# A change to a kernel

A Trainium2 kernel in raw Bass. Each change is traced through the code before it is run; then its result is given, and at the end why.

## The inputs

From the reference program:

~~~python
kernel_name = 'mk_pixart_seq_d1_seqx_r4_915f68'
~~~

The reference program's inputs, by name, type and shape:

~~~text
x: float32 [4, 512, 256]
cond_1024: float32 [4, 256]
ctx_768: float32 [4, 512, 192]
L0_xcond_ln1_w: float32 [256]
L0_xcond_ln1_b: float32 [256]
L0_xcond_g1_w: float32 [256, 256]
L0_xcond_g1_b: float32 [256]
L0_xcond_b1_w: float32 [256, 256]
L0_xcond_b1_b: float32 [256]
L0_xcond_ln2_w: float32 [256]
L0_xcond_ln2_b: float32 [256]
L0_xcond_g2_w: float32 [256, 256]
L0_xcond_g2_b: float32 [256]
L0_xcond_b2_w: float32 [256, 256]
L0_xcond_b2_b: float32 [256]
L0_xcond_sa_wq: float32 [256, 1024]
L0_xcond_sa_wkv: float32 [256, 2048]
L0_xcond_sa_wo: float32 [1024, 256]
L0_xcond_sa_bo: float32 [256]
L0_xcond_ca_lnc_w: float32 [192]
L0_xcond_ca_lnc_b: float32 [192]
L0_xcond_ca_wq: float32 [256, 1024]
L0_xcond_ca_wkv: float32 [192, 2048]
L0_xcond_ca_wo: float32 [1024, 256]
L0_xcond_ca_bo: float32 [256]
L0_xcond_ff_w1: float32 [256, 1024]
L0_xcond_ff_b1: float32 [1024]
L0_xcond_ff_w2: float32 [1024, 256]
L0_xcond_ff_b2: float32 [256]
~~~

## The kernel

This version passes the check below.

~~~python
import concourse.bass as bass
from concourse import mybir
from contextlib import ExitStack
F32 = mybir.dt.float32
F32R = mybir.dt.float32r
ALU = mybir.AluOpType
ACT = mybir.ActivationFunctionType
AX = mybir.AxisListType
NB = 4
N = 512
TT = N // 128
D = 256
KT = D // 128
DC = 192
CK = DC // KT
DH = 64
H = 16
NP = H // 2
FF = 4 * D
FT = FF // 128
EPS = 1e-5
QKV = 3 * 128
WQKV = KT * QKV
WPACK = WQKV + D
PAIRS = 2 * NP * NB
QUADS = PAIRS // 2
FIRST = -4
JOBS = 2 * QUADS
SCALE = DH ** -0.5
LOADS = (5, 7)
def build(nc, x_d, ctx_d, pack_d, cond_d, ada_d, cols_d, ctxln_d, rows_d, w1_d, w2_d, rope_d, out_d):
    stack = ExitStack()
    with stack:
        attention_only = ExitStack()
        def sb(name, shape, dt=F32, where=stack):
            return where.enter_context(nc.sbuf_tensor(name, shape, dt))
        def sem(name):
            return stack.enter_context(nc.semaphore(name))
        x = sb("x", [128, NB, TT, D])
        xn_hi = sb("xn_hi", [128, NB, KT, N], F32R)
        xn_lo = sb("xn_lo", [128, NB, KT, N], F32R)
        ident = sb("ident", [128, 128])
        zero = sb("zero", [128, 1])
        cols = sb("cols", [128, 8 * KT + FT])
        cond = sb("cond", [128, KT, NB])
        ada_scale = sb("ada_scale", [128, 2, KT, NB])
        ada_shift = sb("ada_shift", [128, 2, KT, NB])
        ada_g1 = sb("ada_g1", [128, 2, KT, NB])
        ada_gb = sb("ada_gb", [128, 2, KT, NB])
        bias_rows = sb("bias_rows", [128, 3, D])
        stats = sb("stats", [128, TT, 6])
        mean_var = sb("mean_var", [128, TT, 2])
        rstd = sb("rstd", [128, TT])
        var_eps = sb("var_eps", [128, TT])
        newton = sb("newton", [128, TT])
        centre = sb("centre", [128, TT])
        z = sb("z", [128, TT, D])
        def asb(name, shape, dt=F32):
            return sb(name, shape, dt, attention_only)
        ctx_hi = asb("ctx_hi", [128, NB, KT, N], F32R)
        ctx_lo = asb("ctx_lo", [128, NB, KT, N], F32R)
        w_raw = asb("w_raw", [128, 4, 2 * D])
        tmp = asb("tmp", [128, 2, 2, N])
        lo = asb("lo", [128, 4, 2, N], F32R)
        hi = asb("hi", [128, 2, 2, N], F32R)
        w_hi = asb("w_hi", [128, 4, 2 * D], F32R)
        w_lo = asb("w_lo", [128, 4, 2 * D], F32R)
        rope = asb("rope", [128, 2, N])
        eo = asb("eo", [128, 2, N])
        v = asb("v", [128, 2, TT, D])
        probs = asb("probs", [128, TT, 2, N])
        acc = asb("acc", [128, 2, 2, N])
        neg_max = asb("neg_max", [128, 2, 2, TT])
        max_rows = asb("max_rows", [128, N], F32R)
        pick = asb("pick", [128, 128], F32R)
        ones = asb("ones", [128, DH])
        av = asb("av", [128, N])
        inv = asb("inv", [128, N])
        o_hi = asb("o_hi", [128, 2, N], F32R)
        o_lo = asb("o_lo", [128, 2, N], F32R)
        ctx_in = asb("ctx_in", [128, TT, DC])
        ctx_ln = asb("ctx_ln", [CK, 2, KT])
        attention_only.close()
        w1_hi = sb("w1_hi", [128, KT, FF], F32R)
        w1_lo = sb("w1_lo", [128, KT, FF], F32R)
        w2_hi = sb("w2_hi", [128, FT, D], F32R)
        w2_lo = sb("w2_lo", [128, FT, D], F32R)
        w1_raw = sb("w1_raw", [128, KT, FF])
        w2_raw = sb("w2_raw", [128, FT, D])
        hid = sb("hid", [128, 4, N])
        hid_hi = sb("hid_hi", [128, 4, N], F32R)
        hid_lo = sb("hid_lo", [128, 4, N], F32R)
        ada_w = probs[:, 0:2, :, :].rearrange("p m k d -> p (m k d)")\
            .rearrange("p (m k d) -> p m k d", m=4, k=KT)
        rope_rows = acc[:, 0, 0, 0:2 * TT * 32].rearrange("p (s t f) -> p s t f", s=2, t=TT)
        y = z.rearrange("p t d -> p (t d)").rearrange("p (r n) -> p r n", r=2)
        raw_qk = lo.bitcast(F32)
        ps = stack.enter_context(nc.psum_tensor("ps", [128, 8, N], F32))
        def sum_ps(g):
            return ps[:, 6 if g == PAIRS - 1 else 0, :]
        av_ps = ps[:, 1, :]
        job_ps = (ps[:, 3, :], ps[:, 4, :])
        side_ps = (ps[:, 5, :], ps[:, 6, :])
        last_ps = (ps[:, 7, :], ps[:, 6, :])
        def ln_ps(n, r):
            return ps[:, (6 if n >= LAST - 1 else 1, 7)[r], :]
        def score_ps(i):
            return ps[:, 2 * (i % 2):2 * (i % 2) + 2, :]
        def peak_ps(i):
            return ps[:, 4 + 2 * (i % 2):6 + 2 * (i % 2), :]
        ada_in = sem("ada_in")
        ada2_in = sem("ada2_in")
        cols_in = sem("cols_in")
        rope_in = sem("rope_in")
        rows_in = sem("rows_in")
        x_in = [sem(f"x_in{b}") for b in range(NB)]
        ctx_loaded = sem("ctx_loaded")
        const_ready = sem("const_ready")
        ada_mm = sem("ada_mm")
        ada_step = sem("ada_step")
        rope_wide = sem("rope_wide")
        rope_turned = sem("rope_turned")
        rope_kept = sem("rope_kept")
        ln_step = sem("ln_step")
        ln_guess = sem("ln_guess")
        ln_newton = sem("ln_newton")
        ln_rows = sem("ln_rows")
        ln_turned = sem("ln_turned")
        ln_scaled = sem("ln_scaled")
        ln_split = sem("ln_split")
        biased = sem("biased")
        w_loaded = sem("w_loaded")
        w_high = sem("w_high")
        w_split = sem("w_split")
        projected = sem("projected")
        roped = sem("roped")
        rotated = sem("rotated")
        landed = sem("landed")
        qk_high = sem("qk_high")
        qk_low = sem("qk_low")
        peaked = sem("peaked")
        maxed = sem("maxed")
        max_landed = sem("max_landed")
        v_projected = sem("v_projected")
        v_kept = sem("v_kept")
        scored = sem("scored")
        exped = sem("exped")
        added = sem("added")
        averaged = sem("averaged")
        av_kept = sem("av_kept")
        summed = sem("summed")
        logged = sem("logged")
        guessed = sem("guessed")
        corrected = sem("corrected")
        inverted = sem("inverted")
        o_ready = sem("o_ready")
        o_high = sem("o_high")
        o_low = sem("o_low")
        o_projected = sem("o_projected")
        o_added = sem("o_added")
        ffw_loaded = sem("ffw_loaded")
        ffw2_loaded = sem("ffw2_loaded")
        ffw_high = sem("ffw_high")
        ffw_split = sem("ffw_split")
        hid_mm = sem("hid_mm")
        hid_ready = sem("hid_ready")
        hid_rounded = sem("hid_rounded")
        hid_split = sem("hid_split")
        y_step = sem("y_step")
        y_added = sem("y_added")
        stored = sem("stored")
        X, C = 0, 1
        order = [(X, b, 0) for b in range(NB)]
        order += [(C, b, 0) for b in range(NB)]
        order += [(X, b, 0) for b in range(NB)]
        order += [(X, b, 1) for b in range(NB)]
        LAST = len(order) - 1
        def norm_of(kind, sublayer, b):
            return NB + b if kind == C else (b, 2 * NB + b, 3 * NB + b)[sublayer]
        norm_at = {n: (2 * n - 5, 2 * n - 5, 2 * n - 5, True) for n in range(1, NB)}
        for b in range(NB):
            norm_at[norm_of(C, 0, b)] = (5 + 4 * b, 6 + 4 * b, 7 + 4 * b, False)
            p = QUADS - 5 + 2 * b
            norm_at[norm_of(X, 1, b)] = (p, p, p, True)
        norm_at[norm_of(X, 2, 0)] = (PAIRS - 5, PAIRS - 4, PAIRS - 3, False)
        norm_at[norm_of(X, 2, 1)] = (PAIRS - 3, PAIRS - 2, PAIRS - 1, False)
        norm_at[norm_of(X, 2, 2)] = (PAIRS - 1, None, None, False)
        stats_in = {at[0]: n for n, at in norm_at.items()}
        rows_in_period = {at[1]: n for n, at in norm_at.items()}
        turned_in = {at[2]: n for n, at in norm_at.items()}
        low_in = {at[2] + 1: n for n, at in norm_at.items() if at[2]}
        STATS = 2 * TT + 1
        STEPS = 6
        ADA_STEPS = 4 * KT
        split_in = {8 * w + dp: (w + 1, m) for w in range(NP - 1) for m, dp in enumerate((3, 4, 6, 9))}
        def source(n):
            kind, b, _ = order[n]
            return (x[:, b, :, :], 128) if kind == X else (ctx_in[:, :, :], CK)
        def quad(u):
            w, b = divmod(u, NB)
            return w, b, w // (NP // 2)
        def is_pair(g):
            return 0 <= g < PAIRS
        def is_quad(u):
            return 0 <= u < QUADS
        def is_job(j):
            return 0 <= j < JOBS
        def loads_until(w):
            return 16 * sum(LOADS[i // (NP // 2)] for i in range(w + 1))
        def refine_rstd(eng, n):
            eng.wait_ge(ln_guess, 2 * n + 2)
            eng.tensor_tensor(newton[:, :], rstd[:, :], rstd[:, :], ALU.mult).then_inc(ln_newton, 1)
            eng.wait_ge(ln_newton, STEPS * n + 1)
            eng.tensor_tensor(newton[:, :], newton[:, :], var_eps[:, :], ALU.mult).then_inc(ln_newton, 1)
            eng.wait_ge(ln_newton, STEPS * n + 2)
            eng.tensor_scalar(newton[:, :], newton[:, :], -0.5, 1.5, ALU.mult, ALU.add).then_inc(ln_newton, 1)
            eng.wait_ge(ln_newton, STEPS * n + 3)
            eng.tensor_tensor(rstd[:, :], newton[:, :], rstd[:, :], ALU.mult).then_inc(ln_newton, 1)
            eng.wait_ge(ln_newton, STEPS * n + 4)
            eng.tensor_tensor(newton[:, :], mean_var[:, :, 0], rstd[:, :], ALU.mult).then_inc(ln_newton, 1)
            eng.wait_ge(ln_newton, STEPS * n + 5)
            eng.tensor_scalar(centre[:, :], newton[:, :], -1.0, None, ALU.mult).then_inc(ln_newton, 1)
        def norm_split(eng, n, r):
            kind, b, _ = order[n]
            rows = source(n)[1]
            high, low = (xn_hi, xn_lo) if kind == X else (ctx_hi, ctx_lo)
            eng.wait_ge(ln_scaled, 2 * n + r + 1)
            eng.tensor_tensor(low[0:rows, b, r, :], y[0:rows, r, :], high[0:rows, b, r, :], ALU.subtract)\
               .then_inc(ln_split, 1)
        block = stack.enter_context(nc.Block())
        @block.sync
        def _(sp):
            def load_weights(w):
                raw = w_raw.rearrange("p m (k a c) -> p m k a c", k=KT, a=2)
                for a in range(2):
                    pack = pack_d[2 * w + a]
                    if w < NP // 2:
                        for kt in range(KT):
                            sp.dma_start(raw[:, 0:3, kt, a, :],
                                         pack[:, kt * QKV:(kt + 1) * QKV].rearrange("p (m c) -> p m c", m=3))\
                              .then_inc(w_loaded, 16)
                    else:
                        sp.dma_start(raw[:, 0, :, a, :], pack[:, 0:KT * 128].rearrange("p (k c) -> p k c", k=KT))\
                          .then_inc(w_loaded, 16)
                        for kt in range(KT):
                            at = KT * 128 + kt * 256
                            sp.dma_start(raw[0:CK, 1:3, kt, a, :],
                                         pack[0:CK, at:at + 256].rearrange("p (m c) -> p m c", m=2))\
                              .then_inc(w_loaded, 16)
                sp.dma_start(w_raw[:, 3, :].rearrange("p (a c) -> p a c", a=2),
                             pack_d[2 * w:2 * w + 2, :, WQKV:WPACK].rearrange("a p c -> p a c"))\
                  .then_inc(w_loaded, 16)
            def load_ctx(b):
                sp.dma_start(ctx_in[:, :, :], ctx_d[b].rearrange("(t p) d -> p t d", p=128)).then_inc(ctx_loaded, 16)
            def land(j):
                u, k = divmod(j, 2)
                sp.wait_ge(rotated, 2 * j + 1)
                for a in range(2):
                    g = 2 * u + a
                    if g >= 4:
                        sp.wait_ge(scored, 4 * (g - 4) + 4)
                    for e in range(2):
                        if a == 0 and e == 1:
                            sp.wait_ge(rotated, 2 * j + 2)
                        for h in range(2):
                            rows = DH * h + 32 * e
                            at = 32 * (2 * a + h)
                            sp.dma_start(raw_qk[rows:rows + 32, g % 4, k, :], eo[at:at + 32, e, :])\
                              .then_inc(landed, 16)
            def land_max(g):
                sp.wait_ge(maxed, 4 * g + 4)
                if g == 0:
                    sp.wait_ge(const_ready, 6)
                else:
                    sp.wait_ge(scored, 4 * (g - 1) + 4)
                for h in range(2):
                    sp.dma_start(max_rows[DH * h:DH * h + 1, :].bitcast(F32), neg_max[:, g % 2, h, :])\
                      .then_inc(max_landed, 16)
            sp.dma_start(x[:, 0, :, :], x_d[0].rearrange("(t p) d -> p t d", p=128)).then_inc(x_in[0], 16)
            load_weights(0)
            for b in range(1, NB):
                sp.dma_start(x[:, b, :, :], x_d[b].rearrange("(t p) d -> p t d", p=128)).then_inc(x_in[b], 16)
            load_ctx(0)
            for p in range(FIRST, PAIRS):
                if is_pair(p + 1):
                    land_max(p + 1)
                if is_job(p + 4):
                    land(p + 4)
                if p % 8 == 1 and p // 8 < NP - 1:
                    w = p // 8
                    sp.wait_ge(w_split, 4 * w + 4)
                    load_weights(w + 1)
                n = rows_in_period.get(p)
                if n is not None and order[n][0] == C and order[n][1] + 1 < NB:
                    sp.wait_ge(ln_rows, TT * (n + 1))
                    load_ctx(order[n][1] + 1)
                if p == PAIRS - 6:
                    sp.wait_ge(w_split, 4 * NP)
                    sp.dma_start(w1_raw[:, :, :], w1_d).then_inc(ffw_loaded, 16)
            sp.wait_ge(rotated, 2 * JOBS)
            sp.dma_start(w2_raw[:, :, :], w2_d).then_inc(ffw2_loaded, 16)
            for b in range(NB):
                sp.wait_ge(y_added, b + 1)
                sp.dma_start(out_d[b].rearrange("(t p) d -> p t d", p=128), x[:, b, :, :]).then_inc(stored, 16)
            sp.wait_ge(stored, 16 * NB)
        @block.gpsimd
        def _(pool):
            pool.memset(ident[:, :], 0.0).then_inc(const_ready, 1)
            pool.memset(zero[:, :], 0.0).then_inc(const_ready, 1)
            pool.memset(pick[:, :].bitcast(F32), 1.0).then_inc(const_ready, 1)
            pool.memset(max_rows[:, :].bitcast(F32), 0.0).then_inc(const_ready, 1)
            pool.memset(ones[:, :], 1.0).then_inc(const_ready, 1)
            pool.wait_ge(const_ready, 5)
            pool.affine_select(out=ident[:, :], in_=ident[:, :], compare_op=ALU.not_equal, fill=1.0,
                               base=0, pattern=[[-1, 128]], channel_multiplier=1).then_inc(const_ready, 1)
            def add_probs(g, i):
                if i == 1:
                    pool.wait_ge(exped, 4 * g + 2)
                    if g > 1:
                        pool.wait_ge(summed, g - 1)
                    elif g == 0:
                        pool.wait_ge(rope_wide, 2)
                    pool.tensor_tensor(acc[:, g % 2, :, :], probs[:, 0, :, :], probs[:, 1, :, :], ALU.add)\
                        .then_inc(added, 1)
                else:
                    pool.wait_ge(exped, 4 * g + i + 1)
                    pool.wait_ge(added, 3 * g + i - 1)
                    pool.tensor_tensor(acc[:, g % 2, :, :], acc[:, g % 2, :, :], probs[:, i, :, :], ALU.add).then_inc(added, 1)
            def rotate(j):
                pool.wait_ge(roped, 2 * j + 2)
                if j > 0:
                    pool.wait_ge(landed, 128 * j)
                else:
                    pool.wait_ge(rope_turned, 1)
                pool.tensor_tensor(eo[:, 0, :], tmp[:, 0, 0, :], tmp[:, 1, 1, :], ALU.subtract).then_inc(rotated, 1)
                pool.tensor_tensor(eo[:, 1, :], tmp[:, 0, 1, :], tmp[:, 1, 0, :], ALU.add).then_inc(rotated, 1)
            def add_bias(n):
                b = order[n][1]
                sublayer = sum(1 for kind, _, _ in order[:n] if kind == X) // NB
                pool.wait_ge(ln_rows, TT * (n + 1))
                pool.tensor_tensor(x[:, b, :, :], x[:, b, :, :],
                                   bias_rows[:, sublayer, :].unsqueeze(1).broadcast_to([128, TT, D]),
                                   ALU.add).then_inc(biased, 1)
            def period(p):
                if p in low_in:
                    norm_split(pool, low_in[p], 0)
                    norm_split(pool, low_in[p], 1)
                if is_pair(p):
                    add_probs(p, 1)
                    add_probs(p, 2)
                n = stats_in.get(p)
                if n is not None and norm_at[n][3]:
                    refine_rstd(pool, n)
                if is_pair(p):
                    add_probs(p, 3)
                if n is not None and not norm_at[n][3]:
                    refine_rstd(pool, n)
                if is_job(p + 4):
                    rotate(p + 4)
                n = rows_in_period.get(p)
                if n is not None and order[n][0] == X:
                    add_bias(n)
            pool.wait_ge(rows_in, 16)
            add_bias(0)
            for p in range(FIRST, PAIRS):
                period(p)
            norm_split(pool, LAST - 2, 0)
            norm_split(pool, LAST - 2, 1)
            for n in (LAST - 1, LAST):
                norm_split(pool, n, 0)
                norm_split(pool, n, 1)
                add_bias(n)
        @block.scalar
        def _(act):
            act.preload_act_table_set("natural_log_exp_and_others")
            act.dma_start(cond[:, :, :], cond_d).then_inc(ada_in, 16)
            act.dma_start(ada_w[:, 0:2, :, :], ada_d[:, 0:2]).then_inc(ada_in, 16)
            act.dma_start(cols[:, :], cols_d).then_inc(cols_in, 16)
            act.dma_start(rope_rows[:, 0, :, :], rope_d[:, 0, :, 2, 0:32]).then_inc(rope_in, 16)
            act.dma_start(rope_rows[:, 1, :, :], rope_d[:, 1, :, 2, 32:64]).then_inc(rope_in, 16)
            act.dma_start(ada_w[:, 2:4, :, :], ada_d[:, 2:4]).then_inc(ada2_in, 16)
            act.dma_start(ctx_ln[:, :, :], ctxln_d).then_inc(cols_in, 16)
            act.dma_start(bias_rows[:, :, :], rows_d.partition_broadcast(128)).then_inc(rows_in, 16)
            def guess_rstd(n):
                act.wait_ge(ln_step, STATS * (n + 1))
                act.activation(rstd[:, :], var_eps[:, :], ACT.Ln).then_inc(ln_guess, 1)
                act.wait_ge(ln_guess, 2 * n + 1)
                act.activation(rstd[:, :], rstd[:, :], ACT.Exp, scale=-0.5).then_inc(ln_guess, 1)
            def norm_rows(n):
                src, rows = source(n)
                act.wait_ge(ln_newton, STEPS * (n + 1))
                if n > 0:
                    act.wait_ge(ln_split, 2 * n)
                for tt in range(TT):
                    act.activation(z[:, tt, 0:KT * rows], src[:, tt, :], ACT.Identity, bias=centre[:, tt:tt + 1],
                                   scale=rstd[:, tt:tt + 1]).then_inc(ln_rows, 1)
            def norm(n, r):
                kind, b, ada = order[n]
                rows = source(n)[1]
                act.wait_ge(ln_turned, 2 * n + 2)
                if kind == X:
                    scale, shift = ada_scale[:, ada, r, b:b + 1], ada_shift[:, ada, r, b:b + 1]
                else:
                    scale, shift = ctx_ln[:, 0, r:r + 1], ctx_ln[:, 1, r:r + 1]
                high = (xn_hi if kind == X else ctx_hi)[0:rows, b, r, :]
                turned_rows = ln_ps(n, r)[0:rows, :]
                act.activation(y[0:rows, r, :], turned_rows, ACT.Identity, bias=shift, scale=scale)
                act.activation(high, turned_rows, ACT.Identity, bias=shift, scale=scale).then_inc(ln_scaled, 1)
            def split_weights(w, m):
                act.wait_ge(w_loaded, loads_until(w))
                if w > 0:
                    last = NB * w - 1
                    if m == 0:
                        act.wait_ge(projected, 4 * last + 2)
                    elif m == 1:
                        act.wait_ge(projected, 4 * last + 4)
                    elif m == 2:
                        act.wait_ge(v_projected, 2 * last + 2)
                    else:
                        act.wait_ge(o_projected, 2 * last + 2)
                if m < 2:
                    for kt in range(KT):
                        c = slice(kt * D, (kt + 1) * D)
                        copied = act.copy(w_hi[:, m, c].rearrange("p (e a f) -> p e a f", e=2, a=4),
                                          w_raw[:, m, c].rearrange("p (a e f) -> p e a f", e=2, a=4))
                    copied.then_inc(w_high, 1)
                else:
                    act.copy(w_hi[:, m, :], w_raw[:, m, :]).then_inc(w_high, 1)
            def exp(g, i):
                act.wait_ge(scored, 4 * g + i + 1)
                if g > 0:
                    act.wait_ge(averaged, 4 * (g - 1) + i + 1)
                    act.wait_ge(added, 3 * (g - 1) + max(i, 1))
                act.activation(probs[:, i, :, :], score_ps(i), ACT.Exp, scale=SCALE).then_inc(exped, 1)
            def guess_inverse(g):
                act.wait_ge(summed, g + 1)
                if g > 0:
                    act.wait_ge(inverted, g)
                act.activation(inv[:, :], sum_ps(g), ACT.Ln).then_inc(logged, 1)
                act.wait_ge(logged, g + 1)
                act.activation(inv[:, :], inv[:, :], ACT.Exp, scale=-1.0).then_inc(guessed, 1)
            def high_qk(g):
                act.wait_ge(landed, 128 * (2 * (g // 2) + 2))
                if g >= 2:
                    act.wait_ge(scored, 4 * (g - 2) + 4)
                act.copy(hi[:, g % 2, :, :], raw_qk[:, g % 4, :, :]).then_inc(qk_high, 1)
            def keep_av(g):
                act.wait_ge(averaged, 4 * g + 4)
                if g > 0:
                    act.wait_ge(o_ready, g)
                act.copy(av[:, :], av_ps).then_inc(av_kept, 1)
            def high_o(g):
                act.wait_ge(o_ready, g + 1)
                if g >= 2:
                    act.wait_ge(o_projected, 2 * (g // 2))
                act.copy(o_hi[:, g % 2, :], sum_ps(g)).then_inc(o_high, 1)
            def keep_v(u, r):
                act.wait_ge(v_projected, 2 * u + r + 1)
                if u >= 2:
                    act.wait_ge(averaged, 4 * (2 * u - 3) + 4)
                act.copy(v[:, u % 2, 2 * r:2 * r + 2, :],
                         side_ps[r].rearrange("p (t d) -> p t d", t=2)).then_inc(v_kept, 1)
            def split_ffw(m, c):
                cut = slice(c * N, (c + 1) * N)
                if m == 0:
                    act.wait_ge(v_projected, 2 * QUADS)
                    act.wait_ge(ffw_loaded, 16)
                    high, raw = w1_hi.rearrange("p k f -> p (k f)"), w1_raw.rearrange("p k f -> p (k f)")
                else:
                    act.wait_ge(ffw2_loaded, 16)
                    high, raw = w2_hi.rearrange("p k f -> p (k f)"), w2_raw.rearrange("p k f -> p (k f)")
                act.copy(high[:, cut], raw[:, cut]).then_inc(ffw_high, 1)
            def period(p):
                u = p // 2
                if is_pair(p):
                    for i in range(TT):
                        exp(p, i)
                if is_pair(p - 1):
                    guess_inverse(p - 1)
                if is_pair(p + 2):
                    high_qk(p + 2)
                n = stats_in.get(p)
                at_once = n is not None and norm_at[n][3]
                if at_once:
                    guess_rstd(n)
                    norm_rows(n)
                if is_pair(p - 1):
                    high_o(p - 1)
                if is_pair(p):
                    keep_av(p)
                if n is not None and not at_once:
                    guess_rstd(n)
                keeps_v = p % 2 == 1 and is_quad(u + 1)
                for r in range(2):
                    if p in turned_in:
                        norm(turned_in[p], r)
                    if keeps_v:
                        keep_v(u + 1, r)
                n = rows_in_period.get(p)
                if n is not None and not norm_at[n][3]:
                    norm_rows(n)
                if p in split_in:
                    split_weights(*split_in[p])
                if p in (PAIRS - 2, PAIRS - 1):
                    for c in range(4):
                        split_ffw(p - PAIRS + 2, c)
            split_weights(0, 0)
            act.wait_ge(rope_in, 32)
            for s in range(2):
                act.copy(eo[:, s, :].rearrange("p (t h f) -> p t h f", t=TT, h=4),
                         rope_rows[:, s, :, :].unsqueeze(2).broadcast_to([128, TT, 4, 32])).then_inc(rope_wide, 1)
            act.wait_ge(rope_turned, 1)
            act.copy(rope[:, :, :], ps[:, 1:3, :]).then_inc(rope_kept, 1)
            split_weights(0, 1)
            guess_rstd(0)
            norm_rows(0)
            act.wait_ge(cols_in, 32)
            act.wait_ge(ada_step, ADA_STEPS)
            norm(0, 0)
            norm(0, 1)
            split_weights(0, 2)
            split_weights(0, 3)
            act.wait_ge(ada_step, 2 * ADA_STEPS)
            for p in range(FIRST, PAIRS):
                period(p)
            def gelu(b, f):
                act.wait_ge(hid_mm, 8 * b + f + 1)
                if f >= 4:
                    act.wait_ge(hid_split, 8 * b + f - 3)
                act.activation(hid[:, f % 4, :], ps[:, (f + 2) % 4, :], ACT.Gelu,
                               bias=cols[:, 8 * KT + f:8 * KT + f + 1]).then_inc(hid_ready, 1)
            norm_rows(LAST - 1)
            gelu(0, 0)
            gelu(0, 1)
            gelu(0, 2)
            act.preload_act_table_set("natural_log_exp_and_others")
            guess_inverse(PAIRS - 1)
            gelu(0, 3)
            high_o(PAIRS - 1)
            gelu(0, 4)
            gelu(0, 5)
            norm(LAST - 1, 0)
            norm(LAST - 1, 1)
            gelu(0, 6)
            gelu(0, 7)
            act.preload_act_table_set("natural_log_exp_and_others")
            guess_rstd(LAST)
            gelu(1, 0)
            norm_rows(LAST)
            for f in range(1, 5):
                gelu(1, f)
            norm(LAST, 0)
            norm(LAST, 1)
            for f in range(5, FT):
                gelu(1, f)
            for b in range(2, NB):
                for f in range(FT):
                    gelu(b, f)
        @block.tensor
        def _(pe):
            def modulate(a):
                pe.wait_ge(*((ada_in, 32), (ada2_in, 16))[a])
                for m in (2 * a, 2 * a + 1):
                    for kt in range(KT):
                        for kc in range(KT):
                            mm = pe.matmul(side_ps[a][:, (m * KT + kt) * NB:(m * KT + kt + 1) * NB],
                                           ada_w[:, m, kc, kt * 128:(kt + 1) * 128], cond[:, kc, :],
                                           start=(kc == 0), stop=(kc == KT - 1))
                mm.then_inc(ada_mm, 1)
            def turn_rope():
                pe.wait_ge(const_ready, 6)
                pe.wait_ge(rope_wide, 2)
                for s in range(2):
                    for tt in range(TT):
                        mm = pe.transpose(ps[:, 1 + s, tt * 128:(tt + 1) * 128],
                                          eo[:, s, tt * 128:(tt + 1) * 128], ident[:, :])
                mm.then_inc(rope_turned, 1)
            def parts(out, a_hi, a_lo, b_hi, b_lo, first=True, last=True):
                pe.matmul(out, a_hi, b_hi, start=first, stop=False)
                pe.matmul(out, a_hi, b_lo, start=False, stop=False)
                return pe.matmul(out, a_lo, b_hi, start=False, stop=last)
            def norm(n, r):
                rows = source(n)[1]
                if r == 0:
                    pe.wait_ge(ln_rows, TT * (n + 1))
                    if 0 < n < LAST - 1 and norm_at[n][2] > 0:
                        pe.wait_ge(av_kept, norm_at[n][2] + 1)
                out = ln_ps(n, r)
                for tt in range(TT):
                    mm = pe.transpose(out[0:rows, tt * 128:(tt + 1) * 128],
                                      z[:, tt, r * rows:(r + 1) * rows], ident[:, :])
                mm.then_inc(ln_turned, 1)
            def project(j):
                u, k = divmod(j, 2)
                w, b, phase = quad(u)
                pe.wait_ge(w_split, 4 * w + k + 1)
                pe.wait_ge(ln_split, 2 * norm_of(X, phase, b) + 2)
                if k == 1 and phase == 1:
                    pe.wait_ge(ln_split, 2 * norm_of(C, 0, b) + 2)
                    rows, a_hi, a_lo = CK, ctx_hi, ctx_lo
                else:
                    rows, a_hi, a_lo = 128, xn_hi, xn_lo
                for e in range(2):
                    if 0 < j < 4:
                        pe.wait_ge(roped, 2 * (j - 1) + e + 1)
                    for kt in range(KT):
                        c = slice(kt * 256 + e * 128, kt * 256 + (e + 1) * 128)
                        mm = parts(job_ps[e], w_hi[0:rows, k, c], w_lo[0:rows, k, c],
                                   a_hi[0:rows, b, kt, :], a_lo[0:rows, b, kt, :], kt == 0, kt == KT - 1)
                    mm.then_inc(projected, 1)
            def project_v(u, r):
                w, b, phase = quad(u)
                if r == 0:
                    pe.wait_ge(w_split, 4 * w + 3)
                    if u == 0:
                        pe.wait_ge(ada_step, 2 * ADA_STEPS)
                rows, a_hi, a_lo = (CK, ctx_hi, ctx_lo) if phase == 1 else (128, xn_hi, xn_lo)
                for t in range(2):
                    cut = slice((2 * r + t) * 128, (2 * r + t + 1) * 128)
                    for kt in range(KT):
                        c = slice(kt * 256, (kt + 1) * 256)
                        mm = parts(side_ps[r][:, t * D:(t + 1) * D], a_hi[0:rows, b, kt, cut], a_lo[0:rows, b, kt, cut],
                                   w_hi[0:rows, 2, c], w_lo[0:rows, 2, c], kt == 0, kt == KT - 1)
                mm.then_inc(v_projected, 1)
            def project_out(u, r):
                w = quad(u)[0]
                if r == 0:
                    pe.wait_ge(o_low, 2 * u + 2)
                    pe.wait_ge(w_split, 4 * w + 4)
                out = last_ps[r] if u == QUADS - 1 else side_ps[r]
                for t in range(2):
                    cut = slice((2 * r + t) * 128, (2 * r + t + 1) * 128)
                    for a in range(2):
                        c = slice(a * D, (a + 1) * D)
                        mm = parts(out[:, t * D:(t + 1) * D], o_hi[:, a, cut], o_lo[:, a, cut],
                                   w_hi[:, 3, c], w_lo[:, 3, c], a == 0, a == 1)
                mm.then_inc(o_projected, 1)
            def side_free(p, r):
                u = p // 2
                if p % 2 == 0 and is_quad(u - 1):
                    pe.wait_ge(o_added, 2 * (u - 1) + r + 1)
                if p % 2 == 1 and is_quad(u + 1):
                    pe.wait_ge(v_kept, 2 * (u + 1) + r + 1)
            def score(g, kt):
                if kt == 0:
                    pe.wait_ge(qk_low, g + 1)
                    pe.wait_ge(max_landed, 32 * (g + 1))
                    if g > 0:
                        pe.wait_ge(av_kept, g)
                    if g > 1:
                        pe.wait_ge(o_low, g - 1)
                    if g - 1 in turned_in:
                        pe.wait_ge(ln_scaled, 2 * turned_in[g - 1] + 1)
                if kt >= 2:
                    pe.wait_ge(exped, 4 * g + kt - 1)
                cut = slice(kt * 128, (kt + 1) * 128)
                out = score_ps(kt)
                half = (slice(0, DH), slice(DH, 128))
                q_hi, k_hi = hi[:, g % 2, 0, :], hi[:, g % 2, 1, :]
                q_lo, k_lo = lo[:, g % 4, 0, :], lo[:, g % 4, 1, :]
                for h in range(2):
                    pe.matmul(out[:, h, :], pick[half[h], :], max_rows[half[h], :], start=True, stop=False)
                for h in range(2):
                    pe.matmul(out[:, h, :], k_hi[half[h], cut], q_hi[half[h], :], start=False, stop=False)
                for h in range(2):
                    pe.matmul(out[:, h, :], k_hi[half[h], cut], q_lo[half[h], :], start=False, stop=False)
                for h in range(2):
                    mm = pe.matmul(out[:, h, :], k_lo[half[h], cut], q_hi[half[h], :], start=False, stop=True)
                mm.then_inc(scored, 1)
            def peak(g, i):
                p = g - 1
                if i == 0:
                    pe.wait_ge(qk_high, g + 1)
                    if is_job(p + 3):
                        pe.wait_ge(roped, 2 * (p + 3) + 2)
                if i < 2:
                    side_free(p - 1, i)
                    if i == 1 and p - 1 in turned_in:
                        pe.wait_ge(ln_scaled, 2 * turned_in[p - 1] + 2)
                else:
                    pe.wait_ge(maxed, 4 * g + i - 1)
                cut = slice(i, N, TT)
                out = peak_ps(i)
                for h in range(2):
                    half = slice(DH * h, DH * h + DH)
                    mm = pe.matmul(out[:, h, :], hi[half, g % 2, 0, cut], hi[half, g % 2, 1, :], start=True, stop=True)
                mm.then_inc(peaked, 1)
            def total(g):
                pe.wait_ge(added, 3 * g + 3)
                if is_pair(g + 1):
                    pe.wait_ge(exped, 4 * (g + 1) + 3)
                else:
                    pe.wait_ge(o_added, 2 * (QUADS - 1))
                for h in range(2):
                    mm = pe.matmul(sum_ps(g)[DH * h:DH * h + DH, :], ones[:, :], acc[:, g % 2, h, :], start=True, stop=True)
                mm.then_inc(summed, 1)
            def average(g, kt):
                u, a = divmod(g, 2)
                if kt == 0:
                    pe.wait_ge(v_kept, 2 * u + 2)
                    pe.wait_ge(exped, 4 * g + 3)
                elif kt == 3:
                    pe.wait_ge(exped, 4 * g + 4)
                for h in range(2):
                    c = a * 128 + h * DH
                    mm = pe.matmul(av_ps[DH * h:DH * h + DH, :], v[:, u % 2, kt, c:c + DH], probs[:, kt, h, :],
                                   start=(kt == 0), stop=(kt == TT - 1))
                mm.then_inc(averaged, 1)
            def period(p):
                u = p // 2
                for i in range(TT):
                    if is_pair(p):
                        score(p, i)
                    if is_pair(p + 1):
                        peak(p + 1, i)
                if is_pair(p - 1):
                    total(p - 1)
                if is_pair(p):
                    for kt in range(TT):
                        average(p, kt)
                if is_pair(p + 1):
                    pe.wait_ge(maxed, 4 * (p + 1) + 4)
                if is_job(p + 4):
                    project(p + 4)
                n = turned_in.get(p)
                if n is not None:
                    norm(n, 0)
                    norm(n, 1)
                if p % 2 == 0 and is_quad(u - 1):
                    project_out(u - 1, 0)
                    project_out(u - 1, 1)
                if p % 2 == 1 and is_quad(u + 1):
                    project_v(u + 1, 0)
                    project_v(u + 1, 1)
            turn_rope()
            norm(0, 0)
            norm(0, 1)
            modulate(0)
            modulate(1)
            for p in range(FIRST, PAIRS):
                period(p)
            def mlp(b):
                pe.wait_ge(ln_split, 2 * (norm_of(X, 2, 0) + b) + 2)
                def hidden(f):
                    if f >= 4:
                        pe.wait_ge(hid_ready, 8 * b + f - 3)
                    if b == 0 and f == 2:
                        pe.wait_ge(o_low, PAIRS - 1)
                    if b == 0 and f == 3:
                        pe.wait_ge(av_kept, PAIRS)
                    cut = slice(f * 128, (f + 1) * 128)
                    for kt in range(KT):
                        mm = parts(ps[:, (f + 2) % 4, :], w1_hi[:, kt, cut], w1_lo[:, kt, cut],
                                   xn_hi[:, b, kt, :], xn_lo[:, b, kt, :], kt == 0, kt == KT - 1)
                    mm.then_inc(hid_mm, 1)
                def down(f):
                    if f == 0 and b > 0:
                        pe.wait_ge(y_added, b)
                    pe.wait_ge(hid_split, 8 * b + f + 1)
                    for tt in range(TT):
                        out = ps[:, 4 + tt // 2, tt % 2 * D:(tt % 2 + 1) * D]
                        cut = slice(tt * 128, (tt + 1) * 128)
                        high, low = hid_hi[:, f % 4, cut], hid_lo[:, f % 4, cut]
                        for n, (a, c) in enumerate(((high, w2_hi), (high, w2_lo), (low, w2_hi))):
                            mm = pe.matmul(out, a, c[:, f, :], start=(f == 0 and n == 0 and tt % 2 == 0),
                                           stop=(f == FT - 1 and n == 2), skip_group_check=True)
                    mm.then_inc(y_step, 1)
                def blocks(first, last):
                    for f in range(first, last):
                        if f + 3 < FT:
                            hidden(f + 3)
                        down(f)
                for f in range(3):
                    hidden(f)
                if b == 0:
                    total(PAIRS - 1)
                    pe.wait_ge(ffw_split, 8)
                    blocks(0, 3)
                    project_out(QUADS - 1, 0)
                    project_out(QUADS - 1, 1)
                    blocks(3, 5)
                    pe.wait_ge(o_added, 2 * QUADS)
                    norm(LAST - 1, 0)
                    norm(LAST - 1, 1)
                    blocks(5, FT)
                elif b == 1:
                    blocks(0, 4)
                    pe.wait_ge(ln_scaled, 2 * LAST)
                    norm(LAST, 0)
                    norm(LAST, 1)
                    blocks(4, FT)
                else:
                    blocks(0, FT)
            pe.wait_ge(ffw_split, 4)
            pe.wait_ge(o_added, 2 * (QUADS - 1))
            for b in range(NB):
                mlp(b)
        @block.vector
        def _(dve):
            def gamma(a, kt, beta=0):
                at = ((2 * a + beta) * KT + kt) * NB
                return side_ps[a][:, at:at + NB]
            def col(j, kt):
                return cols[:, j * KT + kt:j * KT + kt + 1]
            def modulate(a):
                dve.wait_ge(ada_mm, a + 1)
                dve.wait_ge(cols_in, 32)
                for kt in range(KT):
                    dve.tensor_scalar(ada_g1[:, a, kt, :], gamma(a, kt), col(4 * a + 2, kt), 1.0, ALU.add, ALU.add)\
                       .then_inc(ada_step, 1)
                at = 4 * KT * a + KT
                dve.wait_ge(ada_step, at)
                for kt in range(KT):
                    dve.scalar_tensor_tensor(ada_gb[:, a, kt, :], ada_g1[:, a, kt, :], col(4 * a + 1, kt),
                                             gamma(a, kt, 1), ALU.mult, ALU.add).then_inc(ada_step, 1)
                for kt in range(KT):
                    dve.tensor_scalar(ada_scale[:, a, kt, :], ada_g1[:, a, kt, :], col(4 * a, kt), None, ALU.mult)\
                       .then_inc(ada_step, 1)
                dve.wait_ge(ada_step, at + 2 * KT)
                for kt in range(KT):
                    dve.tensor_scalar(ada_shift[:, a, kt, :], ada_gb[:, a, kt, :], col(4 * a + 3, kt), None, ALU.add)\
                       .then_inc(ada_step, 1)
            def norm_stats(n):
                kind, b, _ = order[n]
                src = source(n)[0]
                if kind == C:
                    dve.wait_ge(ctx_loaded, 16 * (b + 1))
                elif n < NB:
                    dve.wait_ge(x_in[b], 16)
                else:
                    sublayer = (n - NB) // NB
                    dve.wait_ge(o_added, 2 * (NB * (NP // 2 * sublayer - 1) + b) + 2)
                for tt in range(TT):
                    dve.bn_stats(stats[:, tt, :], src[:, tt, :]).then_inc(ln_step, 1)
                dve.wait_ge(ln_step, STATS * n + TT)
                if n > 0:
                    dve.wait_ge(ln_rows, TT * n)
                for tt in range(TT):
                    dve.bn_aggr(mean_var[:, tt, :], stats[:, tt, :]).then_inc(ln_step, 1)
                dve.wait_ge(ln_step, STATS * n + 2 * TT)
                dve.tensor_scalar(var_eps[:, :], mean_var[:, :, 1], EPS, None, ALU.add).then_inc(ln_step, 1)
            def split_weights(w, m):
                dve.wait_ge(w_high, 4 * w + m + 1)
                if m < 2:
                    for kt in range(KT):
                        c = slice(kt * D, (kt + 1) * D)
                        split = dve.tensor_tensor(w_lo[:, m, c].rearrange("p (e a f) -> p e a f", e=2, a=4),
                                                  w_raw[:, m, c].rearrange("p (a e f) -> p e a f", e=2, a=4),
                                                  w_hi[:, m, c].rearrange("p (e a f) -> p e a f", e=2, a=4),
                                                  ALU.subtract)
                    split.then_inc(w_split, 1)
                else:
                    dve.tensor_tensor(w_lo[:, m, :], w_raw[:, m, :], w_hi[:, m, :], ALU.subtract)\
                       .then_inc(w_split, 1)
            def peak(g, i):
                dve.wait_ge(peaked, 4 * g + i + 1)
                if i == 0 and g > 1:
                    dve.wait_ge(max_landed, 32 * (g - 1))
                dve.tensor_reduce(neg_max[:, g % 2, :, i], peak_ps(i), AX.X, ALU.max, negate=True).then_inc(maxed, 1)
            def normalise(g):
                dve.wait_ge(guessed, g + 1)
                o_ps = sum_ps(g)
                dve.scalar_tensor_tensor(o_ps, o_ps, -1.0, inv[:, :], ALU.mult, ALU.mult).then_inc(corrected, 1)
                dve.wait_ge(corrected, g + 1)
                dve.scalar_tensor_tensor(o_ps, o_ps, 2.0, inv[:, :], ALU.add, ALU.mult).then_inc(inverted, 1)
                dve.wait_ge(inverted, g + 1)
                dve.wait_ge(av_kept, g + 1)
                dve.tensor_tensor(o_ps, o_ps, av[:, :], ALU.mult).then_inc(o_ready, 1)
            def low_o(g):
                dve.wait_ge(o_high, g + 1)
                dve.tensor_tensor(o_lo[:, g % 2, :], sum_ps(g), o_hi[:, g % 2, :], ALU.subtract).then_inc(o_low, 1)
            def low_qk(g):
                dve.wait_ge(qk_high, g + 1)
                dve.tensor_tensor(lo[:, g % 4, :, :], raw_qk[:, g % 4, :, :], hi[:, g % 2, :, :], ALU.subtract)\
                   .then_inc(qk_low, 1)
            def rotate(j, e):
                dve.wait_ge(projected, 2 * j + e + 1)
                if j == 0:
                    dve.wait_ge(rope_kept, 1)
                elif e == 0:
                    dve.wait_ge(rotated, 2 * j)
                dve.tensor_tensor(tmp[:, e, :, :], job_ps[e].unsqueeze(1).broadcast_to([128, 2, N]), rope[:, :, :],
                                  ALU.mult).then_inc(roped, 1)
            def add_out(u, r):
                _, b, phase = quad(u)
                if r == 0:
                    dve.wait_ge(biased, NB * phase + b + 1)
                dve.wait_ge(o_projected, 2 * u + r + 1)
                rows = x[:, b, 2 * r:2 * r + 2, :]
                out = last_ps[r] if u == QUADS - 1 else side_ps[r]
                dve.tensor_tensor(rows, out.rearrange("p (t d) -> p t d", d=D), rows, ALU.add)\
                   .then_inc(o_added, 1)
            def split_ffw(m, c):
                cut = slice(c * N, (c + 1) * N)
                dve.wait_ge(ffw_high, 4 * m + c + 1)
                high, low, raw = ((w1_hi, w1_lo, w1_raw), (w2_hi, w2_lo, w2_raw))[m]
                flat = [t.rearrange("p k f -> p (k f)") for t in (high, low, raw)]
                dve.tensor_tensor(flat[1][:, cut], flat[2][:, cut], flat[0][:, cut], ALU.subtract)\
                   .then_inc(ffw_split, 1)
            def period(p):
                u = p // 2
                if is_pair(p + 1):
                    for i in range(TT):
                        peak(p + 1, i)
                n = stats_in.get(p)
                if n is not None:
                    norm_stats(n)
                if is_pair(p - 1):
                    normalise(p - 1)
                    low_o(p - 1)
                if n is None and is_pair(p + 2):
                    low_qk(p + 2)
                if is_job(p + 4):
                    rotate(p + 4, 0)
                    rotate(p + 4, 1)
                if n is not None and is_pair(p + 2):
                    low_qk(p + 2)
                if p % 2 == 0 and is_quad(u - 1):
                    add_out(u - 1, 0)
                    add_out(u - 1, 1)
                if p in split_in:
                    split_weights(*split_in[p])
                if p in (PAIRS - 2, PAIRS - 1):
                    for c in range(4):
                        split_ffw(p - PAIRS + 2, c)
            norm_stats(0)
            refine_rstd(dve, 0)
            split_weights(0, 0)
            split_weights(0, 1)
            modulate(0)
            norm_split(dve, 0, 0)
            norm_split(dve, 0, 1)
            modulate(1)
            split_weights(0, 2)
            split_weights(0, 3)
            for p in range(FIRST, PAIRS):
                period(p)
            def split_hid(b, f):
                dve.wait_ge(hid_ready, 8 * b + f + 1)
                if f >= 4:
                    dve.wait_ge(y_step, 8 * b + f - 3)
                dve.tensor_copy(hid_hi[:, f % 4, :], hid[:, f % 4, :]).then_inc(hid_rounded, 1)
                dve.wait_ge(hid_rounded, 8 * b + f + 1)
                dve.tensor_tensor(hid_lo[:, f % 4, :], hid[:, f % 4, :], hid_hi[:, f % 4, :], ALU.subtract)\
                   .then_inc(hid_split, 1)
            def add_y(b):
                dve.wait_ge(biased, 2 * NB + b + 1)
                dve.wait_ge(y_step, 8 * b + 8)
                rows = x[:, b, :, :].rearrange("p t d -> p (t d)")
                dve.tensor_tensor(rows, ps[:, 4:6, :].rearrange("p a n -> p (a n)"), rows, ALU.add)\
                   .then_inc(y_added, 1)
            for f in range(3):
                split_hid(0, f)
            normalise(PAIRS - 1)
            split_hid(0, 3)
            low_o(PAIRS - 1)
            split_hid(0, 4)
            add_out(QUADS - 1, 0)
            add_out(QUADS - 1, 1)
            split_hid(0, 5)
            norm_stats(LAST)
            split_hid(0, 6)
            split_hid(0, 7)
            add_y(0)
            refine_rstd(dve, LAST)
            for b in range(1, NB):
                for f in range(FT):
                    split_hid(b, f)
                add_y(b)
def rotation_table():
    import numpy as np
    inv = np.float32(1.0) / np.float32(10000.0) ** (np.arange(0, DH, 2, dtype=np.float32) / np.float32(DH))
    angle = np.arange(N, dtype=np.float32)[:, None] * inv[None, :]
    cos, sin = np.cos(angle), np.sin(angle)
    both = np.stack([np.concatenate([cos, cos], 1), np.concatenate([-sin, sin], 1)])
    both = both.reshape(2, TT, 128, 1, DH).transpose(2, 0, 1, 3, 4)
    factor = np.array([DH ** -0.5] * 2 + [1.0] * 2, np.float32).reshape(1, 1, 1, 4, 1)
    return np.ascontiguousarray(both * factor, np.float32)
def kernel(**inputs):
    import numpy as np
    import concourse.bacc as bacc
    from concourse.bass_utils import run_bass_kernel_spmd
    def get(name):
        return np.asarray(inputs[name if name in inputs else "L0_xcond_" + name])
    def by_rows(a, tiles):
        return a.reshape(tiles, -1, a.shape[-1]).transpose(1, 0, 2)
    def pairs(a, apart):
        a = a.reshape(-1, NP, 2, DH // 2, 2) if apart else a.reshape(-1, NP, 2, 2, DH // 2)
        if apart:
            a = a.transpose(0, 1, 2, 4, 3)
        return a.reshape(-1, NP, 128).transpose(1, 0, 2)
    mid = H * DH
    pack = np.zeros((2 * NP, 128, WPACK), np.float32)
    for first, kind in ((0, "sa"), (NP, "ca")):
        wq, wkv, wo = get(kind + "_wq"), get(kind + "_wkv"), get(kind + "_wo")
        q, k, v = pairs(wq, True), pairs(wkv[:, :mid], True), pairs(wkv[:, mid:], False)
        for p in range(NP):
            if first == 0:
                qkv = by_rows(np.concatenate([q[p], k[p], v[p]], 1), KT)
                pack[p, :, 0:WQKV] = qkv.reshape(128, WQKV)
            else:
                pack[first + p, :, 0:KT * 128] = by_rows(q[p], KT).reshape(128, KT * 128)
                kv = by_rows(np.concatenate([k[p], v[p]], 1), KT)
                pack[first + p, 0:CK, KT * 128:WQKV] = kv.reshape(CK, KT * 256)
            pack[first + p, :, WQKV:WPACK] = wo[p * 128:(p + 1) * 128]
    columns = [get(n).reshape(KT, 128).T for n in
               ("ln1_w", "ln1_b", "g1_b", "b1_b", "ln2_w", "ln2_b", "g2_b", "b2_b")]
    columns.append(get("ff_b1").reshape(FT, 128).T)
    arrays = {
        "x_dram": get("x"),
        "ctx_dram": get("ctx_768"),
        "pack_dram": pack,
        "cond_dram": by_rows(get("cond_1024").T, KT),
        "ada_dram": np.stack([by_rows(get(n), KT) for n in ("g1_w", "b1_w", "g2_w", "b2_w")], 1),
        "cols_dram": np.concatenate(columns, 1),
        "ctxln_dram": np.stack([get(n).reshape(KT, CK).T for n in ("ca_lnc_w", "ca_lnc_b")], 1),
        "rows_dram": np.stack([get(n) for n in ("sa_bo", "ca_bo", "ff_b2")]),
        "w1_dram": by_rows(get("ff_w1"), KT),
        "w2_dram": by_rows(get("ff_w2"), FT),
        "rope_dram": rotation_table(),
    }
    arrays = {n: np.ascontiguousarray(a) for n, a in arrays.items()}
    nc = bacc.Bacc("TRN2", target_bir_lowering=False, num_devices=1)
    args = [nc.dram_tensor(n, a.shape, mybir.dt.from_np(a.dtype), kind="ExternalInput").ap()
            for n, a in arrays.items()]
    out = nc.dram_tensor("out", (NB, N, D), F32, kind="ExternalOutput").ap()
    build(nc, *args, out)
    return run_bass_kernel_spmd(nc, [arrays], core_ids=[0]).results[0]["out"]
~~~

## The check

Each version is built for the chip and then run in the instruction-level simulator with its race detector on. The run must end, and the outputs must be finite and agree with the reference within bounds. A version can fail by a data race, a semaphore race, a deadlock, NaN or inf, wrong values, a read of memory that it has not written, or a refusal by the build. The simulator fills memory that was never written with NaN and refuses most reads of bytes that still belong to an earlier tile.

## Change 1, to the kernel above

~~~diff
--- before.py
+++ after.py
@@ -527,7 +527,7 @@
                 act.wait_ge(hid_mm, 8 * b + f + 1)
                 if f >= 4:
                     act.wait_ge(hid_split, 8 * b + f - 3)
-                act.activation(hid[:, f % 4, :], ps[:, (f + 2) % 4, :], ACT.Gelu,
+                act.activation(hid[:, f % 4, :], ps[:, (f + 3) % 4, :], ACT.Gelu,
                                bias=cols[:, 8 * KT + f:8 * KT + f + 1]).then_inc(hid_ready, 1)
             norm_rows(LAST - 1)
             gelu(0, 0)
@@ -744,13 +744,14 @@
                 def hidden(f):
                     if f >= 4:
                         pe.wait_ge(hid_ready, 8 * b + f - 3)
+                    if b == 0 and f == 1:
+                        pe.wait_ge(o_low, PAIRS - 1)
                     if b == 0 and f == 2:
-                        pe.wait_ge(o_low, PAIRS - 1)
-                    if b == 0 and f == 3:
                         pe.wait_ge(av_kept, PAIRS)
+                        pe.wait_ge(ln_scaled, 2 * (LAST - 1))
                     cut = slice(f * 128, (f + 1) * 128)
                     for kt in range(KT):
-                        mm = parts(ps[:, (f + 2) % 4, :], w1_hi[:, kt, cut], w1_lo[:, kt, cut],
+                        mm = parts(ps[:, (f + 3) % 4, :], w1_hi[:, kt, cut], w1_lo[:, kt, cut],
                                    xn_hi[:, b, kt, :], xn_lo[:, b, kt, :], kt == 0, kt == KT - 1)
                     mm.then_inc(hid_mm, 1)
                 def down(f):
~~~

### Trace

1. Hunks in order.
 - `gelu(b, f)`: its read of `ps` moves from bank `(f + 2) % 4` to `(f + 3) % 4`.
 - `hidden(f)` waits, b == 0: `o_low >= PAIRS - 1` moves from f = 2 to f = 1. `av_kept >= PAIRS` moves from f = 3 to f = 2, joined by a new `ln_scaled >= 2 * (LAST - 1)`.
 - `hidden(f)` output: the `parts(...)` target moves to bank `(f + 3) % 4`.

2. Constants: PAIRS = 2·8·4 = 64, QUADS = 32, `order` has 16 entries, LAST = 15. The new wait values are `o_low` 63, `av_kept` 64 and `ln_scaled` 28. Banks for f = 0..7 become 3, 0, 1, 2, 3, 0, 1, 2; before they were 2, 3, 0, 1, and so on. Producer and consumer use the same formula. `split_hid` reads only `hid`, and `down` writes banks 4 and 5, so no third site names the old bank.

3. f = 0 takes bank 3 with no bank wait. Earlier users are `score_ps(1)` and `score_ps(3)` (banks 2, 3) and `job_ps[0]`. Is exp(63, 3) finished reading? In period 63, `average(63, 3)` does `pe.wait_ge(exped, 4 * g + 4)` = 256, ahead of the MLP on the PE queue. The last job, 63, is projected in period 59, and `peak(60, 0)`, issued earlier in that period, checks only job 62's `roped`. Job 63 therefore needs another check: in period 60, `peak(61, 0)` has p = 60, and `is_job(63)` holds, so it waits `roped >= 128`, which is both halves of job 63. Bank 3 is free.

4. f = 1 takes bank 0. Its last users are score(63, 2), read by exp(63, 2), and `sum_ps(62)`. `total(62)` waits `exped >= 255` before overwriting bank 0, so the exp read is closed. `sum_ps(62)` is rewritten by `normalise(62)`, read by `high_o(62)`, then by `low_o(62)`, whose increment brings `o_low` to 63. `low_o` waits `o_high >= 63`, so the ScalarE read precedes it as well. The moved wait sits exactly at the first write of bank 0. `sum_ps(63)` is bank 6, outside the rotation.

5. f = 2 takes bank 1, the most crowded one. `av_ps` of pair 63 is read by `keep_av(63)`, giving `av_kept` 64. Then norm 13 (`norm_of(X, 2, 1)`, turned in period 63) transposes into `ln_ps(13, 0)`: 13 >= 14 is false, so that is bank 1. ScalarE reads it twice in `norm(13, 0)`, with the increment on the second activation. Formerly bank 1 was first reused by f = 3, issued after `pe.wait_ge(ffw_split, 8)`, and the ScalarE weight copies feeding that come after norm 13. Now f = 2 is issued before that line, so is the read open? The added wait closes it: each norm adds 2, norms 0..13 give 28, and 28 is reached only after both halves of norm 13. ScalarE is a strict FIFO queue, as the Trainium skill's PSUM page states, and the counted activation is the second read.

6. f = 3 takes bank 2 with no wait. Its last reader is exp(63, 3) or exp(63, 1), covered by `exped` 256 as in step 3. `job_ps` does not include bank 2. It is free.

7. Wrap: f >= 4 waits `hid_ready >= 8b + f - 3`, which is gelu(b, f-4), the same bank under period 4; f = 4 waits for the read of bank 3 by gelu(b, 0). At b = 1, f = 0 reuses bank 3 after gelu(0, 4). `down(7)` of b = 0 waited `hid_split >= 8`, and every split follows its gelu, so all eight reads are done. The same holds for b = 2 and 3.

8. Could the earlier waits form a cycle? `o_low` 63 needs `summed` 63 from `total(62)`, issued in period 63, plus the ScalarE and VectorE work of period 63; none needs `hid_mm`. `ln_scaled` 28 needs `ln_turned` 28, from PE in period 63, and ScalarE reaches norm 13 before any gelu. `av_kept` 64 likewise precedes norm 13. `norm_rows(14)` ahead of gelu(0, 0) needs `ln_newton` from GpSimd, independent of `hidden`. There is no cycle.

9. Semaphore cleanliness: `ln_scaled` is raised only by ScalarE and never cleared. Norm 14's increments depend on PE transposes issued later, so 28 cannot be met early by other increments.

10. Operands stay legal: one full bank of 512 fp32 per group, with start on the first matmul. Weights and `xn` reads are unchanged behind `ffw_split` 4 and `ln_split` 26. The riskiest access is hidden(2) into bank 1 against norm 13's readers, closed by `pe.wait_ge(ln_scaled, 2 * (LAST - 1))`. The forecast is a pass.

Verdict before the run: it passes the check (chance of passing: 95 in 100).

### Result

The version passed the check. It also gave the right result on a Trainium2 chip.

## Why change 1 passed

A near version failed with a data race:

~~~text
PsumBankConflict: PSUM bank conflict (core 0): Activation READ(ps) and the earlier PE WRITE(ps) both use PSUM bank 1, partitions 0-31, and nothing orders them: the earlier instruction is PE instruction #5632 and engine Activation is only synchronized with PE instructions through #5614.
Prior Instruction I-11895 :  PE Matmult out=[dt.float32@ps_set+512:[[4096, 128], [1, 512]]] in=[dt.float32r@xn_hi_set+512:[[4096, 128], [1, 512]], dt.float32r@w1_lo_set+1280:[[2048, 128], [1, 128]]] start_tensor_calc=False stop_tensor_calc=True tile_size=(128, 128) tile_position=(0, 0)  update:S[hid_mm]++1
[cut]
~~~

From that version to this one:

~~~diff
--- before.py
+++ after.py
@@ -749,5 +749,4 @@
                     if b == 0 and f == 2:
                         pe.wait_ge(av_kept, PAIRS)
-                    if b == 0 and f == 3:
                         pe.wait_ge(ln_scaled, 2 * (LAST - 1))
                     cut = slice(f * 128, (f + 1) * 128)
~~~

The riskiest place is bank 1. With `(f + 3) % 4`, `hidden(2)` becomes its first MLP writer. Norm 13 is turned in period 63 (`norm_at[norm_of(X, 2, 1)]`), and `ln_ps(13, 0)` is bank 1. ScalarE reads it twice in `norm(13, 0)`, and only the second activation increments `ln_scaled`.

In the kernel before the change bank 1 was first reused by f = 3, after `pe.wait_ge(ffw_split, 8)`. The ScalarE copies behind that count follow norm 13 on its queue, so the reads were done. `hidden(2)` is issued before that line.

The added `pe.wait_ge(ln_scaled, 2 * (LAST - 1))` closes the gap: 28 is reached only after both halves of norms 0 to 13.

The near version held that wait back to f = 3. Its message names a PE write at `ps_set+512` (bank 1) with `w1_lo_set+1280`, that is kt = 1 and f = 2, updating `hid_mm`. The reader's line is cut; it is likely `norm(13, 0)`. ScalarE was synchronized with PE only through #5614, before #5632.

The rule, from the PSUM page and the message, is that two engines' accesses to one bank and quadrant must be ordered. Bank 0 is held by `o_low` 63 at f = 1.

The trace in hindsight. The forecast was right, and for the right cause. Step 5 decided it: it found norm 13's reads of bank 1, the earlier position of `hidden(2)` relative to `ffw_split` 8, and the wait for 28 that closes it.

One aside is false: step 2 says "`split_hid` reads only `hid`". Its subtraction also reads `hid_hi`. Neither is in `ps`, so no bank conclusion changes.

The clean run agrees with steps 3, 4, 6 and 7 on banks 3, 0 and 2 and the wrap, and with step 8 that there is no cycle. The near run bears out step 5's concern. No step rested on left-out lines.

To carry over. When a rotation over PSUM banks is shifted, list the last reader of each bank for its new first writer, and check that every wait, including one formerly implied by a later line, stands before that writer.
